# A change to a kernel

A Trainium2 kernel in raw Bass. Each change is traced through the code before it is run; then its result is given, and at the end why.

## The inputs

From the reference program:

~~~python
kernel_name = 'mk_conv_preact_d2_conv_nchw512_1294a0'
~~~

The reference program's inputs, by name, type and shape:

~~~text
x: float32 [2, 512, 64, 64]
L0_conv_ln_w: float32 [512]
L0_conv_ln_b: float32 [512]
L0_conv_in_proj_w: float32 [2048, 512]
L0_conv_conv_w: float32 [1024, 4]
L0_conv_conv_b: float32 [1024]
L0_conv_x_proj_w: float32 [64, 1024]
L0_conv_dt_proj_w: float32 [1024, 32]
L0_conv_dt_proj_b: float32 [1024]
L0_conv_A_log: float32 [1024, 16]
L0_conv_D_skip: float32 [1024]
L0_conv_out_proj_w: float32 [512, 1024]
L1_conv_m: float32 [1024, 512]
~~~

## The kernel

This version passes the check below. Parts that the changes do not touch are left out, as marked.

~~~python
from contextlib import ExitStack
import concourse.bass as bass
from concourse import mybir
F32 = mybir.dt.float32
F32R = mybir.dt.float32r
U32 = mybir.dt.uint32
ALU = mybir.AluOpType
ACT = mybir.ActivationFunctionType
AXX = mybir.AxisListType.X
P = 128
NB = 2
L = 64 * 64
T = 512
NJ = L // T
NG = NB * NJ
DIM = 512
KC = DIM // P
DI = 1024
KD = DI // P
NS = 16
RANK = 32
TAPS = 4
HIST = TAPS - 1
KM = 1024
KK = KM // P
GN_EPS = 1e-5
LN_EPS = 1e-5
NORM_EPS = 1e-12
MEAN_EPS = 1e-6
RATE = 0.999
DELTA, DU, U, Z = range(4)
class Place:
    def __init__(self, nc, ctx, tag):
        self.nc, self.ctx, self.tag = nc, ctx, tag
    def sb(self, name, shape, dt=F32):
        return self.ctx.enter_context(self.nc.sbuf_tensor(f"{self.tag}_{name}", shape, dt))
    def ps(self, name, shape, dt=F32):
        return self.ctx.enter_context(self.nc.psum_tensor(f"{self.tag}_{name}", shape, dt))
    def sem(self, name):
        return self.ctx.enter_context(self.nc.semaphore(f"{self.tag}_{name}"))
def split_matmul(nc, out, lhs, rhs, start, stop):
    nc.tensor.matmul(out, lhs[0], rhs[0], start=start, stop=False)
    nc.tensor.matmul(out, lhs[1], rhs[0], start=False, stop=False)
    return nc.tensor.matmul(out, lhs[0], rhs[1], start=False, stop=stop)
def group_params(nc, tag, keep, stats, scale, shift):
    n = NB * KC
    with ExitStack() as ctx:
# ... lines 48 to 60 left out
        def _(dve):
            for i in range(n):
                nc.vector.bn_aggr(mv[:, i, :], stats[:, i, :, :]).then_inc(step, 1)
            dve.wait_ge(step, n)
            nc.vector.tensor_copy(mean[:], mv[:, :, 0]).then_inc(step, 1)
            dve.wait_ge(mean_ps, 1)
            dve.wait_ge(step, n + 1)
            nc.vector.tensor_tensor(dev[:], mean[:], ps[:, 0, 0:n], ALU.subtract).then_inc(step, 1)
            dve.wait_ge(step, n + 2)
            nc.vector.tensor_tensor(dev[:], dev[:], dev[:], ALU.mult).then_inc(step, 1)
            dve.wait_ge(step, n + 3)
            nc.vector.tensor_tensor(spread[:], dev[:], mv[:, :, 1], ALU.add).then_inc(step, 1)
            dve.wait_ge(std_done, 1)
            nc.vector.reciprocal(scale[:], std[:]).then_inc(step, 1)
            dve.wait_ge(step, n + 5)
            nc.vector.scalar_tensor_tensor(shift[:], ps[:, 0, 0:n], -1.0, scale[:], ALU.mult, ALU.mult).then_inc(step, 1)
            dve.wait_ge(step, n + 6)
        @block.tensor
        def _(pe):
            pe.wait_ge(step, n + 1)
            nc.tensor.matmul(ps[:, 0, 0:n], keep.gavg[:], mean[:], start=True, stop=True).then_inc(mean_ps, 1)
            pe.wait_ge(step, n + 4)
            nc.tensor.matmul(ps[:, 1, 0:n], keep.gavg[:], spread[:], start=True, stop=True).then_inc(var_ps, 1)
        @block.scalar
        def _(act):
            act.wait_ge(var_ps, 1)
            nc.scalar.activation(std[:], ps[:, 1, 0:n], ACT.Sqrt, bias=keep.gn_eps[:, 0:1]).then_inc(std_done, 1)
def setup(nc, keep, d):
    with ExitStack() as ctx:
# ... lines 90 to 110 left out
        def _(sp):
            sp.dma_start(wf[:], d.w_in).then_inc(weights, 16)
            with sp.Fori(0, NB * KC // 4) as i:
                for s in range(4):
                    sp.wait_ge(stats_done, 4 * i + s + 1)
                    sp.dma_start(xt[:, s, :], x_rows[4 * i + s]).then_inc(x_tile[s], 16)
        @block.gpsimd
        def _(pool):
            for dst, src in ((keep.ident, d.ident), (keep.gavg, d.gavg), (lnw, d.ln_w), (lnb, d.ln_b), (alog, d.a_log),
                             (keep.conv_w, d.conv_w), (keep.conv_b, d.conv_b), (keep.dskip, d.d_skip), (keep.w_xp, d.w_xp)):
                pool.dma_start(dst[:], src).then_inc(consts, 16)
            pool.dma_start(keep.w_dt[0:RANK, :], d.w_dt).then_inc(consts, 16)
            pool.dma_start(keep.w_dt[RANK:RANK + 1, :], d.b_dt).then_inc(consts, 16)
        @block.scalar
        def _(act):
            act.wait_ge(consts, 16 * n_const)
            nc.scalar.activation(alog[:], alog[:], ACT.Exp).then_inc(exp_done, 1)
            act.wait_ge(scaled, KC)
            nc.scalar.activation(keep.w_in[0][:], wf[:], ACT.Copy).then_inc(high, 1)
        @block.tensor
        def _(pe):
            pe.wait_ge(consts, 16 * n_const)
            pe.wait_ge(weights, 16)
            for m in range(2 * KD):
                for k in range(KC):
                    last = nc.tensor.matmul(bias_ps[:, m:m + 1], wf[:, k, m * P:(m + 1) * P], lnb[:, k:k + 1],
                                            start=(k == 0), stop=(k == KC - 1))
            last.then_inc(bias_done, 1)
        @block.vector
        def _(dve):
            nc.vector.memset(keep.gn_eps[:], GN_EPS).then_inc(eps_set, 1)
            nc.vector.memset(keep.mean_w[:], 1.0 / DIM).then_inc(eps_set, 1)
            dve.sem_inc(stats_done, 4)
            dve.wait_ge(consts, 16 * n_const)
            dve.wait_ge(weights, 16)
            dve.wait_ge(bias_done, 1)
            nc.vector.tensor_copy(keep.b_in[:], bias_ps[:, 0:2 * KD]).then_inc(rest, 1)
            for k in range(KC):
                nc.vector.tensor_scalar(wf[:, k, :], wf[:, k, :], lnw[:, k:k + 1], None, ALU.mult).then_inc(scaled, 1)
            dve.wait_ge(exp_done, 1)
            nc.vector.tensor_scalar(keep.neg_a[:], alog[:], -1.0, None, ALU.mult).then_inc(rest, 1)
            with dve.Fori(0, NB * KC // 4) as i:
                for s in range(4):
                    dve.wait_ge(x_tile[s], 16 * i + 16)
                    for j in range(NJ):
                        last = nc.vector.bn_stats(keep.stats[:, 4 * i + s, j, :], xt[:, s, j * T:(j + 1) * T])
                    last.then_inc(stats_done, 1)
            dve.wait_ge(high, 1)
            nc.vector.tensor_tensor(keep.w_in[1][:], wf[:], keep.w_in[0][:].bitcast(F32), ALU.subtract).then_inc(rest, 1)
            dve.wait_ge(rest, 3)
            dve.wait_ge(eps_set, 2)
def front(nc, keep, d):
    with ExitStack() as ctx:
        w = Place(nc, ctx, "fr")
        RING = 6
# ... lines 166 to 221 left out
        NQ = 2 * KD + KD
# ... lines 223 to 230 left out
        def _(sp):
            def load(b, j, g):
                sp.wait_ge(s_xl, g + 1)
                sp.dma_start(v[:], x_view[b, j]).then_inc(s_x, 16)
            def prologue(b, g):
                load(b, 0, g)
                load(b, 1, g + 1)
            def main(b, j, ahead):
                g = b * NJ + j
                sp.wait_ge(s_ev, 2 * KD * g + 2 * KD)
                sp.dma_start(d.spill[g][:, :, Z, :], z[:]).then_inc(st_z, 16)
                sp.wait_ge(s_u, KD * g + KD + 2)
                sp.dma_start(d.spill[g][:, :, U, :], u[:]).then_inc(st_u, 16)
                sp.wait_ge(s_bc, g + 2)
                sp.dma_start(d.bc[g], bc[RANK:64, :]).then_inc(st_bc, 16)
                if ahead >= 2:
                    load(b, j + 2, g + 2)
                sp.wait_ge(s_du, KD * g + KD + KD)
                sp.dma_start(d.spill[g][:, :, DU, :], du[:]).then_inc(st_du, 16)
                sp.dma_start(d.spill[g][:, :, DELTA, :], delta[:]).then_inc(st_dl, 16)
            for s in (st_u, st_z, st_bc, st_dl, st_du):
                sp.sem_inc(s, 16)
            batches(sp, prologue, main, 2)
            for s in (st_u, st_z, st_bc, st_dl, st_du):
                sp.wait_ge(s, 16 * NG + 16)
        @block.gpsimd
        def _(pool):
            def main(b, j, ahead):
                g = b * NJ + j
                for m in range(KD):
                    n = KD * g + m
                    pool.wait_ge(s_rl, n + 1 + KD)
                    pool.wait_ge(s_c, n + 1)
                    nc.gpsimd.tensor_tensor(delta[:, m, :], delta[:, m, :], u1[:, m % 2, :],
                                            ALU.subtract).then_inc(s_rc, 1)
                pool.wait_ge(s_ln, g + 1)
                pool.wait_ge(st_du, 16 * g + 16)
                for m in range(KD):
                    n = KD * g + m
                    pool.wait_ge(s_rc, n + 3)
                    nc.gpsimd.tensor_tensor(delta[:, m, :], delta[:, m, :], e[:, m, :], ALU.add).then_inc(s_dl, 1)
                    pool.wait_ge(s_dl, n + 1 + KD)
                    nc.gpsimd.tensor_tensor(du[:, m, :], u[:, m, :], delta[:, m, :], ALU.mult).then_inc(s_du, 1)
            pool.sem_inc(s_rc, 2)
            pool.sem_inc(s_dl, KD)
            pool.sem_inc(s_du, KD)
            batches(pool, lambda b, g: None, main)
        @block.scalar
        def _(act):
# ... lines 280 to 286 left out
            def square(g, chunks_done):
                act.wait_ge(s_vc, g + 1)
                act.wait_ge(s_var, g + 1)
                act.wait_ge(s_dl, KD * chunks_done + KD)
                nc.scalar.activation(sq, v[:], ACT.Square).then_inc(s_sq, 1)
            def root(g):
                act.wait_ge(s_var, g + 2)
                act.wait_ge(s_rs, g + 1)
                nc.scalar.activation(sd[:], st_ps[:], ACT.Sqrt, bias=keep.gn_eps[:, 0:1]).then_inc(s_sd, 1)
            def split(g):
                act.wait_ge(s_xn, g + 1)
                nc.scalar.activation(xn[0][:], v[:], ACT.Copy).then_inc(s_xh, 1)
            def prologue(b, g):
                norm_v(b, g)
                square(g, g)
                root(g)
                split(g)
# ... lines 304 to 310 left out
            def main(b, j, ahead):
                g = b * NJ + j
                act.wait_ge(st_z, 16 * g + 16)
                for m in range(KD):
                    q = 2 * m
                    act.wait_ge(s_mm, NQ * g + q + 1)
                    act.wait_ge(s_cv, KD * g + m + 1)
                    nc.scalar.activation(xr[:, m % 2, HIST:], mm[:, q % RING, :], ACT.Identity,
                                         bias=keep.b_in[:, m:m + 1]).then_inc(s_ev, 1)
                    if m:
                        silu_u(g, m - 1)
                    act.wait_ge(s_mm, NQ * g + q + 2)
                    nc.scalar.activation(z[:, m, :], mm[:, (q + 1) % RING, :], ACT.Silu,
                                         bias=keep.b_in[:, KD + m:KD + m + 1]).then_inc(s_ev, 1)
                    if m == 2 and ahead:
                        norm_v(b, g + 1)
                    if m == 5 and ahead:
                        square(g + 1, g)
                silu_u(g, KD - 1)
# ... lines 330 to 337 left out
                for m in range(KD):
                    n = KD * g + m
                    q = 2 * KD + m
                    act.wait_ge(s_mm, NQ * g + q + 1)
                    act.wait_ge(s_dl, n + 1)
                    nc.scalar.activation(e[:, m, :], mm[:, q % RING, :], ACT.Abs).then_inc(s_ab, 1)
# ... lines 344 to 347 left out
                    nc.scalar.activation(e[:, m, :], e[:, m, :], ACT.Exp, scale=-1.0).then_inc(s_e, 1)
                    if m == 2 and ahead:
                        split(g + 1)
                act.wait_ge(s_c, KD * g + KD)
# ... lines 352 to 357 left out
            batches(act, prologue, main)
        @block.tensor
        def _(pe):
            def mean(g):
                pe.wait_ge(s_v, g + 1)
                pe.wait_ge(s_rs, g + 1)
                for k in range(KC):
                    last = nc.tensor.matmul(st_ps[:], keep.mean_w[:], v[:, k, :], start=(k == 0), stop=(k == KC - 1))
                last.then_inc(s_mu, 1)
            def var(g):
                pe.wait_ge(s_sq, g + 1)
                for k in range(KC):
                    last = nc.tensor.matmul(st_ps[:], keep.mean_w[:], sq[:, k, :], start=(k == 0), stop=(k == KC - 1))
                last.then_inc(s_var, 1)
            def prologue(b, g):
                mean(g)
                var(g)
            def bank_free(g, q):
                if RING <= q < RING + 2 * KD:
                    pe.wait_ge(s_ev, 2 * KD * g + q - RING + 1)
                else:
                    past = KD * g + (q + KD - RING if q < RING else KD + q - 2 * KD - RING) + 1
                    pe.wait_ge(s_ab, past)
                    pe.wait_ge(s_rl, past)
            def main(b, j, ahead):
                g = b * NJ + j
                pe.wait_ge(s_xh, g + 1)
                pe.wait_ge(s_xl, g + 2)
                for q in range(2 * KD):
                    if q == 7 and ahead:
                        mean(g + 1)
                    if q == 13 and ahead:
                        var(g + 1)
                    bank_free(g, q)
                    col = (q // 2 + (q % 2) * KD) * P
                    for k in range(KC):
                        last = split_matmul(nc, mm[:, q % RING, :], [part[:, k, col:col + P] for part in keep.w_in],
                                            [part[:, k, :] for part in xn], k == 0, k == KC - 1)
                    last.then_inc(s_mm, 1)
                pe.wait_ge(s_dt, g + 1)
                pe.wait_ge(s_bc, g + 1)
                for m in range(KD):
                    pe.wait_ge(s_u, KD * g + m + 3)
                    last = nc.tensor.matmul(xd_ps[:], keep.w_xp[:, m, :], u[:, m, :], start=(m == 0), stop=(m == KD - 1))
                last.then_inc(s_xd, 1)
                pe.wait_ge(s_dt, g + 2)
                for m in range(KD):
                    q = 2 * KD + m
                    bank_free(g, q)
                    nc.tensor.matmul(mm[:, q % RING, :], keep.w_dt[:, m * P:(m + 1) * P], dt[:], start=True,
                                     stop=True).then_inc(s_mm, 1)
            pe.sem_inc(s_var, 1)
            pe.wait_ge(s_one, 1)
            batches(pe, prologue, main)
        @block.vector
        def _(dve):
            nc.vector.memset(dt[RANK:RANK + 1, :], 1.0).then_inc(s_one, 1)
            dve.sem_inc(s_rs, 1)
            dve.sem_inc(s_xl, 1)
            dve.sem_inc(s_cs, 1)
            dve.sem_inc(s_cv, 2)
            def over_blocks(t):
                return t[:].rearrange("p (k t) -> p k t", k=1).broadcast_to([P, KC, T])
            def centre(g):
                dve.wait_ge(s_mu, g + 1)
                nc.vector.tensor_tensor(v[:], v[:], over_blocks(st_ps), ALU.subtract).then_inc(s_vc, 1)
            def normalise(g):
                dve.wait_ge(s_sd, g + 1)
                nc.vector.reciprocal(rs[:], sd[:]).then_inc(s_rs, 1)
                dve.wait_ge(s_rs, g + 2)
                nc.vector.tensor_tensor(v[:], v[:], over_blocks(rs), ALU.mult).then_inc(s_xn, 1)
            def split(g):
                dve.wait_ge(s_xh, g + 1)
                nc.vector.tensor_tensor(xn[1][:], v[:], xn[0][:].bitcast(F32), ALU.subtract).then_inc(s_xl, 1)
            def prologue(b, g):
                nc.vector.memset(hist[:], 0.0).then_inc(s_zero, 1)
                centre(g)
                normalise(g)
                split(g)
                dve.wait_ge(s_zero, b + 1)
            def conv(g, m):
                n = KD * g + m
                base = 5 * n + 1
                slot = m % 2
                dve.wait_ge(s_ev, 2 * n + 1)
                dve.wait_ge(s_cs, 5 * KD * g + 1)
                nc.vector.tensor_copy(xr[:, slot, 0:HIST], hist[:, m, :]).then_inc(s_cs, 1)
                dve.wait_ge(s_cs, base + 1)
                dve.wait_ge(s_u, n + 1)
                nc.vector.tensor_scalar(acc[:, slot, :], xr[:, slot, 0:T], keep.conv_w[:, m, 0:1],
                                        keep.conv_b[:, m:m + 1], ALU.mult, ALU.add).then_inc(s_cs, 1)
                nc.vector.tensor_copy(hist[:, m, :], xr[:, slot, T:T + HIST]).then_inc(s_cs, 1)
                for i in range(1, TAPS):
                    dve.wait_ge(s_cs, base + 2 + (i if i > 1 else 0))
                    last = nc.vector.scalar_tensor_tensor(acc[:, slot, :], xr[:, slot, i:i + T], keep.conv_w[:, m, i:i + 1],
                                                          acc[:, slot, :], ALU.mult, ALU.add)
                    last.then_inc(s_cs if i < TAPS - 1 else s_cv, 1)
            def rounding_error(g, m):
                n = KD * g + m
                slot = m % 2
                dve.wait_ge(s_e, n + 1)
                dve.wait_ge(s_rc, n + 1)
                nc.vector.tensor_scalar(u1[:, slot, :], e[:, m, :], 1.0, None, ALU.add).then_inc(s_u1, 1)
                dve.wait_ge(s_u1, n + 1)
                nc.vector.scalar_tensor_tensor(u1[:, slot, :], u1[:, slot, :], 1.0, e[:, m, :], ALU.subtract,
                                               ALU.subtract).then_inc(s_c, 1)
            def main(b, j, ahead):
                g = b * NJ + j
                for m in range(KD):
                    conv(g, m)
                    if m == 3 and ahead:
                        centre(g + 1)
                if ahead:
                    normalise(g + 1)
                for m in range(KD):
                    rounding_error(g, m)
                    if m == 3 and ahead:
                        split(g + 1)
            batches(dve, prologue, main)
def scan(nc, keep, d):
    NQ = NS // 4
    NC = KD * NQ
    with ExitStack() as ctx:
        w = Place(nc, ctx, "sc")
        b_all = w.sb("b_all", [P, NS, T])
        c_all = w.sb("c_all", [P, NS, T])
        blk = w.sb("blk", [P, 4, 4, T])
        da = w.sb("da", [P, 2, 4, T])
        dbu = w.sb("dbu", [P, 2, 4, T])
        h = w.sb("h", [P, 2, 4, T])
        hc = w.sb("hc", [P, 2, 4, T])
        state = w.sb("state", [P, KD, NS])
        e0 = w.sb("e0", [P, 2, NS])
        carry = w.sb("carry", [P, 2, NS])
        yg = w.sb("yg", [P, 2, T])
        w_out = w.sb("w_out", [P, KD, DIM])
        skip = w.sb("skip", [P, KD, P])
        x_res = w.sb("x_res", [P, KC, T])
        y_ps = w.ps("y_ps", [P, 2, T])
        o_ps = w.ps("o_ps", [P, KC, T])
        s_w = w.sem("w_out_loaded")
        s_skip = w.sem("skip_made")
        s_b = [w.sem(f"b_loaded{q}") for q in range(NQ)]
        s_c = [w.sem(f"c_loaded{q}") for q in range(NQ)]
        s_blk = [w.sem(f"block_loaded{i}") for i in range(4)]
        s_x = w.sem("x_loaded")
        s_zero = w.sem("state_zeroed")
        s_gap = w.sem("decay_gap_zeroed")
        s_da = w.sem("da_done")
        s_dbu = w.sem("dbu_done")
        s_h = w.sem("h_done")
        s_st = w.sem("state_kept")
        s_e0 = w.sem("e0_done")
        s_car = w.sem("carry_done")
        s_first = w.sem("first_column_done")
        s_hc = w.sem("hc_done")
        s_acc = w.sem("hc_summed")
        s_y = w.sem("y_done")
        s_yg = w.sem("gated")
        s_op = w.sem("projected")
        s_res = w.sem("x1_done")
        s_add = w.sem("x1_summed")
        st_x1 = w.sem("x1_stored")
        block = ctx.enter_context(nc.Block())
        x_view = d.x.rearrange("b (k p) (j r) w -> b j p k (r w)", p=P, j=NJ)
        def chunks(eng, body, before=None):
            for b in range(NB):
                if before:
                    before(b)
                body(b, 0, b * NJ, (b - 1, NJ - 1) if b else None)
                with eng.Fori(1, NJ) as j:
                    body(b, j, b * NJ + j, (b, j - 1))
        @block.sync
        def _(sp):
            sp.sem_inc(st_x1, 16)
            sp.dma_start(w_out[:], d.w_out).then_inc(s_w, 16)
            def block_in(g, i):
                sp.wait_ge(s_yg, KD * g + i + 1)
                sp.dma_start(blk[:, i % 4], d.spill[g][:, i]).then_inc(s_blk[i % 4], 16)
            def first_loads(g):
                for i in range(3):
                    block_in(g, i)
                    if i == 0:
                        for q in range(NQ):
                            rows = slice(4 * q, 4 * q + 4)
                            for t, s_t, used, at in ((b_all, s_b, s_dbu, 0), (c_all, s_c, s_hc, NS)):
                                sp.wait_ge(used, NC * g + q + 1)
                                if t is b_all:
                                    sp.wait_ge(s_first, NC * g + q + 1)
                                src = d.bc[g][at + 4 * q:at + 4 * q + 4, :].rearrange("(a n) t -> a n t", a=1)
                                sp.dma_start(t[:, rows, :], src.broadcast_to([P, 4, T])).then_inc(s_t[q], 16)
            def store(g):
                sp.wait_ge(s_res, KC * g + KC + 1)
                sp.dma_start(d.x1[g], x_res[:]).then_inc(st_x1, 16)
            def body(b, j, before, more):
                g = b * NJ + j
                for i in range(3, KD):
                    block_in(g, i)
                    if i == 4 and before:
                        store(g - 1)
                    if i == 5:
                        sp.wait_ge(st_x1, 16 * g + 16)
                        sp.dma_start(x_res[:], x_view[b, j]).then_inc(s_x, 16)
                if more:
                    first_loads(g + 1)
            first_loads(0)
            for b in range(NB):
                body(b, 0, b > 0, True)
                with sp.Fori(1, NJ - 1) as j:
                    body(b, j, True, True)
                body(b, NJ - 1, True, b < NB - 1)
            store(NG - 1)
            sp.wait_ge(st_x1, 16 * NG + 16)
        @block.gpsimd
        def _(pool):
            pool.sem_inc(s_dbu, NQ)
            def body(b, j, g, past):
                for i in range(KD):
                    pool.wait_ge(s_blk[i % 4], 32 * g + 16 * (i // 4) + 16)
                    for q in range(NQ):
                        n = NC * g + NQ * i + q
                        if i == 0:
                            pool.wait_ge(s_b[q], 16 * g + 16)
                        pool.wait_ge(s_h, n + 1)
                        du = blk[:, i % 4, DU:DU + 1, 1:].broadcast_to([P, 4, T - 1])
                        nc.gpsimd.tensor_tensor(dbu[:, q % 2, :, 1:], b_all[:, 4 * q:4 * q + 4, 1:], du,
                                                ALU.mult).then_inc(s_dbu, 1)
            chunks(pool, body)
        @block.scalar
        def _(act):
            def keep_state(k):
                i, q = divmod(k, NQ)
                nc.scalar.activation(state[:, i, 4 * q:4 * q + 4], h[:, k % 2, :, T - 1], ACT.Copy).then_inc(s_st, 1)
            def first_decay(g, i):
                act.wait_ge(s_blk[i % 4], 32 * g + 16 * (i // 4) + 16)
                act.wait_ge(s_car, KD * g + i + 1)
                nc.scalar.activation(e0[:, i % 2, :], keep.neg_a[:, i * NS:(i + 1) * NS], ACT.Exp,
                                     scale=blk[:, i % 4, DELTA, 0:1]).then_inc(s_e0, 1)
            def body(b, j, g, past):
                first_decay(g, 0)
                for k in range(NC):
                    i, q = divmod(k, NQ)
                    act.wait_ge(s_h, NC * g + k + 1)
                    if k >= 2:
                        keep_state(k - 2)
                    elif past:
                        keep_state(NC - 2 + k)
                    for r in range(4):
                        c = i * NS + 4 * q + r
                        last = nc.scalar.activation(da[:, k % 2, r, 1:], blk[:, i % 4, DELTA, 1:], ACT.Exp,
                                                    scale=keep.neg_a[:, c:c + 1])
                    last.then_inc(s_da, 1)
                    if q == 0 and i < KD - 1:
                        first_decay(g, i + 1)
            act.sem_inc(s_st, 2)
            chunks(act, body)
        @block.tensor
        def _(pe):
            pe.sem_inc(s_acc, 2)
            pe.sem_inc(s_op, 2)
            pe.wait_ge(s_w, 16)
            pe.wait_ge(s_skip, KD)
            def project(g, i):
                n = KD * g + i
                pe.wait_ge(s_yg, n + 5)
                if i == 0:
                    pe.wait_ge(s_res, KC * g + 1)
                for m in range(KC):
                    last = nc.tensor.matmul(o_ps[:, m, :], w_out[:, i, m * P:(m + 1) * P], yg[:, i % 2, :],
                                            start=(i == 0), stop=(i == KD - 1))
                last.then_inc(s_op, 1)
            def body(b, j, g, past):
                for i in range(KD):
                    n = KD * g + i
                    pe.wait_ge(s_blk[i % 4], 32 * g + 16 * (i // 4) + 16)
                    pe.wait_ge(s_yg, n + 3)
                    nc.tensor.matmul(y_ps[:, i % 2, :], skip[:, i, :], blk[:, i % 4, U, :], start=True, stop=False)
                    for q in range(NQ):
                        pe.wait_ge(s_hc, NC * g + NQ * i + q + 1 + NQ)
                        for r in range(4):
                            last = nc.tensor.matmul(y_ps[:, i % 2, :], keep.ident[:], hc[:, q % 2, r, :],
                                                    start=False, stop=(q == NQ - 1 and r == 3))
                        last.then_inc(s_acc, 1)
                        if q == 2 and i == 0 and past:
                            project(g - 1, KD - 1)
                        if q == 3 and i:
                            project(g, i - 1)
            chunks(pe, body)
            project(NG - 1, KD - 1)
        @block.vector
        def _(dve):
            for i in range(KD):
                nc.vector.tensor_scalar(skip[:, i, :], keep.ident[:], keep.dskip[:, i:i + 1], None,
                                        ALU.mult).then_inc(s_skip, 1)
            dve.sem_inc(s_h, 2)
            dve.sem_inc(s_car, 2)
            dve.sem_inc(s_first, NQ)
            nc.vector.memset(da[:, :, :, 0], 0.0).then_inc(s_gap, 1)
            dve.wait_ge(s_gap, 1)
            dve.sem_inc(s_hc, NQ)
            dve.sem_inc(s_yg, 4)
            dve.sem_inc(s_res, 1)
            def before(b):
                dve.wait_ge(s_st, b * NJ * NC + 2)
                dve.wait_ge(s_car, KD * NJ * b + 2)
                nc.vector.memset(state[:], 0.0).then_inc(s_zero, 1)
                dve.wait_ge(s_zero, b + 1)
            def gate(g, i):
                n = KD * g + i
                dve.wait_ge(s_acc, NC * g + NQ * i + NQ + 2)
                dve.wait_ge(s_op, n + 1)
                nc.vector.tensor_tensor(yg[:, i % 2, :], y_ps[:, i % 2, :], blk[:, i % 4, Z, :],
                                        ALU.mult).then_inc(s_yg, 1)
            def residual(g, b, j, m):
                dve.wait_ge(s_x, 16 * g + 16)
                dve.wait_ge(s_op, KD * g + KD + 2)
                nc.vector.tensor_tensor(x_res[:, m, :], x_res[:, m, :], o_ps[:, m, :], ALU.add).then_inc(s_add, 1)
                dve.wait_ge(s_add, KC * g + m + 1)
                nc.vector.bn_stats(keep.stats[:, b * KC + m, j, :], x_res[:, m, :]).then_inc(s_res, 1)
            def body(b, j, g, past):
                def carry_in(i):
                    dve.wait_ge(s_e0, KD * g + i + 1)
                    nc.vector.tensor_tensor(carry[:, i % 2, :], e0[:, i % 2, :], state[:, i, :], ALU.mult).then_inc(s_car, 1)
                def first_column(k):
                    i, q = divmod(k, NQ)
                    n = NC * g + k
                    dve.wait_ge(s_h, n + 1)
                    dve.wait_ge(s_car, KD * g + i + 3)
                    if i == 0:
                        dve.wait_ge(s_b[q], 16 * g + 16)
                    nc.vector.scalar_tensor_tensor(dbu[:, k % 2, :, 0], b_all[:, 4 * q:4 * q + 4, 0],
                                                   blk[:, i % 4, DU, 0:1], carry[:, i % 2, 4 * q:4 * q + 4],
                                                   ALU.mult, ALU.add).then_inc(s_first, 1)
                def recur(k):
                    n = NC * g + k
                    dve.wait_ge(s_first, n + 1 + NQ)
                    dve.wait_ge(s_da, n + 1)
                    dve.wait_ge(s_dbu, n + 1 + NQ)
                    dve.wait_ge(s_st, n + 1)
                    dve.wait_ge(s_hc, n - 1 + NQ)
                    flat = [t[:, k % 2].rearrange("p r t -> p (r t)") for t in (h, da, dbu)]
                    nc.vector.tensor_tensor_scan(*flat, 0.0, ALU.mult, ALU.add).then_inc(s_h, 1)
                def weigh(k):
                    i, q = divmod(k, NQ)
                    n = NC * g + k
                    dve.wait_ge(s_h, n + 3)
                    if i == 0:
                        dve.wait_ge(s_c[q], 16 * g + 16)
                    dve.wait_ge(s_acc, n + 1)
                    nc.vector.tensor_tensor(hc[:, k % 2], h[:, k % 2], c_all[:, 4 * q:4 * q + 4, :],
                                            ALU.mult).then_inc(s_hc, 1)
                carry_in(0)
                first_column(0)
                for k in range(NC):
                    recur(k)
                    if k % NQ == 2 and k < NC - NQ:
                        carry_in(k // NQ + 1)
                    if k < NC - 1:
                        first_column(k + 1)
                    if k:
                        weigh(k - 1)
                    if k == 2 and past:
                        gate(g - 1, KD - 1)
                    if k in (4, 5) and past:
                        residual(g - 1, *past, 2 * k - 8)
                        residual(g - 1, *past, 2 * k - 7)
                    if k % NQ == 2 and k > NQ:
                        gate(g, k // NQ - 1)
                weigh(NC - 1)
            chunks(dve, body, before)
            gate(NG - 1, KD - 1)
            for m in range(KC):
                residual(NG - 1, NB - 1, NJ - 1, m)
            dve.wait_ge(s_res, KC * NG + 1)
def memory_setup(nc, keep, d):
    with ExitStack() as ctx:
        w = Place(nc, ctx, "ms")
        mn = w.sb("mn", [P, KK, DIM])
        sq = w.sb("sq", [P, DIM])
        norm = w.sb("norm", [P, KK])
        tr = w.ps("tr", [P, 2, T])
        loads = w.sem("loads")
        s_sq = w.sem("squares")
        s_root = w.sem("root")
        step = w.sem("step")
        s_mn = w.sem("scaled")
        s_tr = w.sem("transposed")
        s_hi = w.sem("high")
        s_lo = w.sem("low")
        block = ctx.enter_context(nc.Block())
        HALVES = [(c, f) for c in range(KC) for f in range(KM // T)]
        PER = T // P
        @block.sync
        def _(sp):
            sp.dma_start(keep.m[:], d.m.rearrange("(k p) c -> p k c", p=P)).then_inc(loads, 16)
            sp.dma_start(keep.iota[:], d.iota.broadcast_to([P, KM])).then_inc(loads, 16)
        @block.scalar
        def _(act):
            act.wait_ge(loads, 32)
            for k in range(KK):
                if k:
                    act.wait_ge(s_sq, k)
                nc.scalar.activation(sq[:], keep.m[:, k, :], ACT.Square, accum_out=norm[:, k:k + 1]).then_inc(s_sq, 1)
            act.wait_ge(s_sq, KK)
            nc.scalar.activation(norm[:], norm[:], ACT.Sqrt).then_inc(s_root, 1)
            for n, (c, f) in enumerate(HALVES):
                act.wait_ge(s_tr, n + 1)
                nc.scalar.activation(keep.mt[0][:, c, f * T:(f + 1) * T], tr[:, n % 2, :], ACT.Copy).then_inc(s_hi, 1)
        @block.tensor
        def _(pe):
            pe.sem_inc(s_lo, 2)
            pe.wait_ge(s_mn, KK)
            for n, (c, f) in enumerate(HALVES):
                pe.wait_ge(s_lo, n + 1)
                for i in range(PER):
                    last = nc.tensor.transpose(tr[:, n % 2, i * P:(i + 1) * P], mn[:, f * PER + i, c * P:(c + 1) * P],
                                               keep.ident[:])
                last.then_inc(s_tr, 1)
        @block.vector
        def _(dve):
            dve.wait_ge(s_root, 1)
            nc.vector.tensor_scalar(norm[:], norm[:], NORM_EPS, None, ALU.max).then_inc(step, 1)
            dve.wait_ge(step, 1)
            nc.vector.reciprocal(norm[:], norm[:]).then_inc(step, 1)
            dve.wait_ge(step, 2)
            for k in range(KK):
                nc.vector.tensor_scalar(mn[:, k, :], keep.m[:, k, :], norm[:, k:k + 1], None, ALU.mult).then_inc(s_mn, 1)
            for n, (c, f) in enumerate(HALVES):
                cols = slice(f * T, (f + 1) * T)
                dve.wait_ge(s_hi, n + 1)
                nc.vector.tensor_tensor(keep.mt[1][:, c, cols], tr[:, n % 2, :], keep.mt[0][:, c, cols].bitcast(F32),
                                        ALU.subtract).then_inc(s_lo, 1)
            dve.wait_ge(s_lo, len(HALVES) + 2)
def assign(nc, keep, d):
    TT = T // P
    with ExitStack() as ctx:
        w = Place(nc, ctx, "as")
        x1 = w.sb("x1", [P, KC, T])
        v = w.sb("v", [P, KC, T])
        vp = [w.sb("v_hi", [P, KC, T], F32R), w.sb("v_lo", [P, KC, T], F32R)]
        xt = [w.sb("xt_hi", [P, TT, DIM], F32R), w.sb("xt_lo", [P, TT, DIM], F32R)]
        sq = w.sb("sq", [P, DIM])
        ss = w.sb("ss", [P, TT])
        nrm = w.sb("nrm", [P, TT])
        rn = w.sb("rn", [P, TT])
        top = w.sb("top", [P, TT, 8])
        nb = w.sb("nb", [P, TT])
        idx = w.sb("idx", [P, TT, 8], U32)
        idxf = w.sb("idxf", [P, TT])
        oh = w.sb("oh", [P, TT, KM], F32R)
        e = w.sb("e", [P, 2, KM])
        es = w.sb("es", [P, TT])
        er = w.sb("er", [P, TT])
        et = w.sb("et", [P, KK, T])
        sc_ps = w.ps("sc_ps", [P, 2, KM])
        tr_ps = w.ps("tr_ps", [P, 2, T])
        sum_ps = w.ps("sum_ps", [P, 2, T])
        s_x = w.sem("x1_loaded")
        s_v = w.sem("v_done")
        s_vh = w.sem("v_hi_done")
        s_vl = w.sem("v_lo_done")
        s_tr = w.sem("transposed")
        s_xh = w.sem("xt_hi_done")
        s_ss = w.sem("squares")
        s_xl = w.sem("xt_lo_done")
        s_nr = w.sem("norm_done")
        s_cl = w.sem("norm_clamped")
        s_rn = w.sem("rn_done")
        s_sc = w.sem("scored")
        s_top = w.sem("top_done")
        s_nb = w.sem("bias_done")
        s_ix = w.sem("index_done")
        s_if = w.sem("index_float")
        s_oh = w.sem("onehot_done")
        s_ex = w.sem("exp_done")
        s_er = w.sem("exp_sum_inverted")
        s_en = w.sem("softmax_done")
        s_et = w.sem("softmax_turned")
        s_sp = w.sem("sums_done")
        s_ad = w.sem("sums_added")
        s_ct = w.sem("counted")
        s_zc = w.sem("count_zeroed")
        s_zs = w.sem("sums_zeroed")
        st_e = w.sem("softmax_stored")
        block = ctx.enter_context(nc.Block())
        NTR = 3 * TT
        def batches(eng, prologue, main, peeled=1):
            for b in range(NB):
                prologue(b, b * NJ)
                with eng.Fori(0, NJ - peeled) as j:
                    main(b, b * NJ + j, peeled)
                for j in range(NJ - peeled, NJ):
                    main(b, b * NJ + j, NJ - 1 - j)
        @block.sync
        def _(sp):
            def load(g):
                sp.dma_start(x1[:], d.x1[g]).then_inc(s_x, 16)
            def prologue(b, g):
                load(g)
                sp.wait_ge(s_v, g + 1)
                load(g + 1)
            def main(b, g, ahead):
                if ahead >= 1:
                    sp.wait_ge(s_v, g + 2)
                if ahead >= 2:
                    load(g + 2)
                sp.wait_ge(s_et, 2 * TT * g + 2 * TT + 1)
                sp.dma_start(d.soft[g], et[:]).then_inc(st_e, 16)
            sp.sem_inc(st_e, 16)
            batches(sp, prologue, main, 2)
            sp.wait_ge(st_e, 16 * NG + 16)
        @block.gpsimd
        def _(pool):
            nc.gpsimd.memset(keep.count[:], 0.0).then_inc(s_zc, 1)
            pool.wait_ge(s_zc, 1)
            def main(b, g, ahead):
                for s in range(TT):
                    n = TT * g + s
                    pool.wait_ge(s_oh, n + 3)
                    pool.wait_ge(s_ct, n + 1)
                    nc.gpsimd.tensor_tensor(keep.count[:], keep.count[:], oh[:, s, :].bitcast(F32),
                                            ALU.add).then_inc(s_ct, 1)
            pool.sem_inc(s_ct, 1)
            batches(pool, lambda b, g: None, main)
            pool.wait_ge(s_ct, TT * NG + 1)
        @block.scalar
        def _(act):
# ... lines 885 to 893 left out
            def split(g):
                act.wait_ge(s_v, g + 1)
                act.wait_ge(s_sc, TT * g + 1)
                nc.scalar.activation(vp[0][:], v[:], ACT.Copy).then_inc(s_vh, 1)
# ... lines 898 to 940 left out
            def prologue(b, g):
                norm_v(b, g)
                split(g)
# ... lines 944 to 946 left out
            batches(act, prologue, main)
        @block.tensor
        def _(pe):
            def turn_exp(g, s):
                pe.wait_ge(s_en, TT * g + s + 1)
                for f in range(2):
                    r = TT + 2 * s + f
                    if r - 2 < TT:
                        pe.wait_ge(s_xl, TT * g + r - 1)
                    else:
                        pe.wait_ge(s_et, 2 * TT * g + r - TT)
                    for i in range(4):
                        k = 4 * f + i
                        last = nc.tensor.transpose(tr_ps[:, r % 2, i * P:(i + 1) * P], e[:, s % 2, k * P:(k + 1) * P],
                                                   keep.ident[:])
                    last.then_inc(s_tr, 1)
            def main(b, g, ahead):
                pe.wait_ge(s_v, g + 1)
                pe.wait_ge(s_et, 2 * TT * g + 1)
                for s in range(TT):
                    if s >= 2:
                        pe.wait_ge(s_xl, TT * g + s - 1)
                    for k in range(KC):
                        last = nc.tensor.transpose(tr_ps[:, s % 2, k * P:(k + 1) * P], v[:, k, s * P:(s + 1) * P],
                                                   keep.ident[:])
                    last.then_inc(s_tr, 1)
                pe.wait_ge(s_vh, g + 1)
                pe.wait_ge(s_vl, g + 2)
                for s in range(TT):
                    n = TT * g + s
                    pe.wait_ge(s_ex, n + 1)
                    pe.wait_ge(s_oh, n + 1)
                    for f in range(KM // T):
                        cols = slice(f * T, (f + 1) * T)
                        for k in range(KC):
                            last = split_matmul(nc, sc_ps[:, s % 2, cols], [t[:, k, s * P:(s + 1) * P] for t in vp],
                                                [t[:, k, cols] for t in keep.mt], k == 0, k == KC - 1)
                    last.then_inc(s_sc, 1)
                    if s >= 2:
                        turn_exp(g, s - 2)
                pe.wait_ge(s_oh, TT * g + TT + 2)
                pe.wait_ge(s_xl, TT * g + TT)
                for k in range(KK):
                    pe.wait_ge(s_ad, KK * g + k + 1)
                    for s in range(TT):
                        nc.tensor.matmul(sum_ps[:, k % 2, :], oh[:, s, k * P:(k + 1) * P], xt[0][:, s, :],
                                         start=(s == 0), stop=False)
                        last = nc.tensor.matmul(sum_ps[:, k % 2, :], oh[:, s, k * P:(k + 1) * P], xt[1][:, s, :],
                                                start=False, stop=(s == TT - 1))
                    last.then_inc(s_sp, 1)
                    if k in (1, 3):
                        turn_exp(g, TT - 2 + k // 2)
            pe.sem_inc(s_tr, 1)
            pe.sem_inc(s_sc, 1)
            pe.sem_inc(s_sp, 1)
            batches(pe, lambda b, g: None, main)
        @block.vector
        def _(dve):
# ... lines 1005 to 1010 left out
            def split(g):
                dve.wait_ge(s_vh, g + 1)
                nc.vector.tensor_tensor(vp[1][:], v[:], vp[0][:].bitcast(F32), ALU.subtract).then_inc(s_vl, 1)
# ... lines 1014 to 1035 left out
            def main(b, g, ahead):
# ... lines 1037 to 1051 left out
                for k in range(KK):
                    n = KK * g + k
                    dve.wait_ge(s_sp, n + 2)
                    nc.vector.tensor_tensor(keep.sums[:, k, :], keep.sums[:, k, :], sum_ps[:, k % 2, :],
                                            ALU.add).then_inc(s_ad, 1)
                    if k == 2 and ahead:
                        split(g + 1)
            batches(dve, lambda b, g: split(g), main)
            dve.wait_ge(s_ad, KK * NG + 2)
def readout(nc, keep, d):
    with ExitStack() as ctx:
# ... lines 1063 to 1068 left out
        x1 = w.sb("x1", [P, 2, KC, T])
        o_ps = w.ps("o_ps", [P, 2, KC, T])
        s_step = w.sem("step")
        s_one = w.sem("ones_set")
# ... lines 1073 to 1085 left out
        def chunks(eng, body):
            with eng.Fori(0, NG // 2) as i:
                for u in range(2):
                    body(2 * i + u, u, i)
        @block.gpsimd
        def _(pool):
            def body(g, u, i):
                pool.wait_ge(s_el, g + 1)
                pool.dma_start(et[:, u], d.soft[g]).then_inc(s_e[u], 16)
                pool.wait_ge(s_st[u], 16 * i + 16)
                pool.dma_start(x1[:, u], d.x1[g]).then_inc(s_x[u], 16)
            chunks(pool, body)
        @block.sync
        def _(sp):
            for u in range(2):
                sp.sem_inc(s_st[u], 16)
            for b in range(NB):
                with sp.Fori(0, NJ // 2) as i:
                    for u in range(2):
                        j = 2 * i + u
                        sp.wait_ge(s_r, KC * (b * NJ + j) + 3 * KC)
                        sp.dma_start(out_view[b, j], x1[:, u]).then_inc(s_st[u], 16)
            for u in range(2):
                sp.wait_ge(s_st[u], 16 * NG // 2 + 16)
        @block.scalar
        def _(act):
            act.wait_ge(s_nm, KK)
            nc.scalar.activation(nm[0][:], keep.m[:], ACT.Copy).then_inc(s_nh, 1)
            def body(g, u, i):
                act.wait_ge(s_e[u], 16 * i + 16)
                act.wait_ge(s_o, KC * g + KC)
                nc.scalar.activation(ep[0][:, u], et[:, u], ACT.Copy).then_inc(s_eh, 1)
            chunks(act, body)
        @block.tensor
        def _(pe):
            pe.sem_inc(s_o, 2 * KC)
            pe.wait_ge(s_one, 1)
            for k in range(KK):
                last = nc.tensor.matmul(o_ps[:, 0, 0, k:k + 1], keep.count[:, k * P:(k + 1) * P], ones[:],
                                        start=True, stop=True)
            last.then_inc(s_cnt, 1)
            pe.wait_ge(s_nl, 1)
            def body(g, u, i):
                pe.wait_ge(s_eh, g + 1)
                pe.wait_ge(s_el, g + 3)
                for m in range(KC):
                    pe.wait_ge(s_r, KC * g + m + 1)
                    for k in range(KK):
                        last = split_matmul(nc, o_ps[:, u, m, :], [t[:, k, m * P:(m + 1) * P] for t in nm],
                                            [t[:, u, k, :] for t in ep], k == 0, k == KK - 1)
                    last.then_inc(s_o, 1)
            chunks(pe, body)
        @block.vector
        def _(dve):
            dve.sem_inc(s_r, 2 * KC)
            dve.sem_inc(s_el, 2)
            nc.vector.memset(ones[:], 1.0).then_inc(s_one, 1)
            nc.vector.tensor_scalar(keep.m[:], keep.m[:], RATE, None, ALU.mult).then_inc(s_step, 1)
            dve.wait_ge(s_cnt, 1)
            nc.vector.tensor_scalar(share[:], o_ps[:, 0, 0, 0:KK], MEAN_EPS, None, ALU.add).then_inc(s_step, 1)
            dve.wait_ge(s_step, 2)
            nc.vector.reciprocal(share[:], share[:]).then_inc(s_step, 1)
            dve.wait_ge(s_step, 3)
            nc.vector.tensor_scalar(share[:], share[:], 1.0 - RATE, None, ALU.mult).then_inc(s_step, 1)
            dve.wait_ge(s_step, 4)
            for k in range(KK):
                nc.vector.scalar_tensor_tensor(keep.m[:, k, :], keep.sums[:, k, :], share[:, k:k + 1], keep.m[:, k, :],
                                               ALU.mult, ALU.add).then_inc(s_nm, 1)
            dve.wait_ge(s_nh, 1)
            nc.vector.tensor_tensor(nm[1][:], keep.m[:], nm[0][:].bitcast(F32), ALU.subtract).then_inc(s_nl, 1)
            def split(g, u):
                dve.wait_ge(s_eh, g + 1)
                nc.vector.tensor_tensor(ep[1][:, u], et[:, u], ep[0][:, u].bitcast(F32), ALU.subtract).then_inc(s_el, 1)
            def residual(g, u, i):
                dve.wait_ge(s_x[u], 16 * i + 16)
                for m in range(KC):
                    dve.wait_ge(s_o, KC * g + m + 1 + 2 * KC)
                    nc.vector.tensor_tensor(x1[:, u, m, :], x1[:, u, m, :], o_ps[:, u, m, :], ALU.add).then_inc(s_r, 1)
            split(0, 0)
            with dve.Fori(0, NG // 2 - 1) as i:
                for u in range(2):
                    split(2 * i + u + 1, 1 - u)
                    residual(2 * i + u, u, i)
            split(NG - 1, 1)
            residual(NG - 2, 0, NG // 2 - 1)
            residual(NG - 1, 1, NG // 2 - 1)
class Names:
    pass
def program(nc, d):
    d.spill = nc.dram_tensor("spill", (NG, P, KD, 4, T), F32).ap()
    d.bc = nc.dram_tensor("bc", (NG, 2 * NS, T), F32).ap()
    d.x1 = nc.dram_tensor("x1", (NG, P, KC, T), F32).ap()
    d.soft = nc.dram_tensor("soft", (NG, P, KK, T), F32).ap()
    keep = Names()
    with ExitStack() as all_phases:
        w = Place(nc, all_phases, "keep")
        keep.ident = w.sb("ident", [P, P])
        keep.gavg = w.sb("gavg", [P, P])
        keep.gn_eps = w.sb("gn_eps", [P, 1])
        keep.stats = w.sb("stats", [P, NB * KC, NJ, 6])
        keep.scale = w.sb("scale", [P, NB * KC])
        keep.shift = w.sb("shift", [P, NB * KC])
# ... lines 1188 to 1217 left out
def kernel(**inputs):
# ... lines 1219 to 1224 left out
    arrays = {
        "x": a["x"],
        "m": a["m"],
        "w_in": rows(a["in_proj_w"].T),
        "w_out": rows(a["out_proj_w"].T),
        "w_xp": rows(a["x_proj_w"].T),
        "w_dt": a["dt_proj_w"].T,
# ... lines 1232 to 1237 left out
        "a_log": rows(a["A_log"]).reshape(P, -1),
        "ident": np.eye(P, dtype=np.float32),
        "gavg": ((channel[:, None] // 16 == channel[None, :] // 16) / np.float32(16)).astype(np.float32),
        "iota": np.arange(KM, dtype=np.float32)[None, :],
    }
    nc = bacc.Bacc("TRN2", target_bir_lowering=False, num_devices=1)
    d = Names()
    sent = {}
    for name, value in arrays.items():
        value = np.ascontiguousarray(value)
        sent[f"in_{name}"] = value
        d.__dict__[name] = nc.dram_tensor(f"in_{name}", value.shape, mybir.dt.from_np(value.dtype), kind="ExternalInput").ap()
    d.out = nc.dram_tensor("out", (NB, DIM, 64, 64), F32, kind="ExternalOutput").ap()
# ... lines 1251 to 1254 left out
~~~

## The check

Each version is built for the chip and then run in the instruction-level simulator with its race detector on. The run must end, and the outputs must be finite and agree with the reference within bounds. A version can fail by a data race, a semaphore race, a deadlock, NaN or inf, wrong values, a read of memory that it has not written, or a refusal by the build. The simulator fills memory that was never written with NaN and refuses most reads of bytes that still belong to an earlier tile.

## Change 1, to the kernel above

~~~diff
--- before.py
+++ after.py
@@ -547,7 +547,7 @@
                                 src = d.bc[g][at + 4 * q:at + 4 * q + 4, :].rearrange("(a n) t -> a n t", a=1)
                                 sp.dma_start(t[:, rows, :], src.broadcast_to([P, 4, T])).then_inc(s_t[q], 16)
             def store(g):
-                sp.wait_ge(s_res, KC * g + KC + 1)
+                sp.wait_ge(s_res, KC * g + 2 * KC)
                 sp.dma_start(d.x1[g], x_res[:]).then_inc(st_x1, 16)
             def body(b, j, before, more):
                 g = b * NJ + j
@@ -614,36 +614,37 @@
         @block.tensor
         def _(pe):
             pe.sem_inc(s_acc, 2)
-            pe.sem_inc(s_op, 2)
+            pe.sem_inc(s_op, 2 * KC)
             pe.wait_ge(s_w, 16)
             pe.wait_ge(s_skip, KD)
-            def project(g, i):
-                n = KD * g + i
-                pe.wait_ge(s_yg, n + 5)
+            def project(g, i, m):
+                if m == 0:
+                    pe.wait_ge(s_yg, KD * g + i + 5)
                 if i == 0:
-                    pe.wait_ge(s_res, KC * g + 1)
-                for m in range(KC):
-                    last = nc.tensor.matmul(o_ps[:, m, :], w_out[:, i, m * P:(m + 1) * P], yg[:, i % 2, :],
-                                            start=(i == 0), stop=(i == KD - 1))
-                last.then_inc(s_op, 1)
+                    pe.wait_ge(s_res, KC * g + m + 1)
+                nc.tensor.matmul(o_ps[:, m, :], w_out[:, i, m * P:(m + 1) * P], yg[:, i % 2, :],
+                                 start=(i == 0), stop=(i == KD - 1)).then_inc(s_op, 1)
             def body(b, j, g, past):
-                for i in range(KD):
+                for k in range(NC):
+                    i, q = divmod(k, NQ)
                     n = KD * g + i
-                    pe.wait_ge(s_blk[i % 4], 32 * g + 16 * (i // 4) + 16)
-                    pe.wait_ge(s_yg, n + 3)
-                    nc.tensor.matmul(y_ps[:, i % 2, :], skip[:, i, :], blk[:, i % 4, U, :], start=True, stop=False)
-                    for q in range(NQ):
-                        pe.wait_ge(s_hc, NC * g + NQ * i + q + 1 + NQ)
-                        for r in range(4):
-                            last = nc.tensor.matmul(y_ps[:, i % 2, :], keep.ident[:], hc[:, q % 2, r, :],
-                                                    start=False, stop=(q == NQ - 1 and r == 3))
-                        last.then_inc(s_acc, 1)
-                        if q == 2 and i == 0 and past:
-                            project(g - 1, KD - 1)
-                        if q == 3 and i:
-                            project(g, i - 1)
+                    if q == 0:
+                        pe.wait_ge(s_blk[i % 4], 32 * g + 16 * (i // 4) + 16)
+                        pe.wait_ge(s_yg, n + 3)
+                        nc.tensor.matmul(y_ps[:, i % 2, :], skip[:, i, :], blk[:, i % 4, U, :], start=True, stop=False)
+                    pe.wait_ge(s_hc, NC * g + k + 1 + NQ)
+                    for r in range(4):
+                        last = nc.tensor.matmul(y_ps[:, i % 2, :], keep.ident[:], hc[:, q % 2, r, :],
+                                                start=False, stop=(q == NQ - 1 and r == 3))
+                    last.then_inc(s_acc, 1)
+                    late, m = divmod(k - 7, KC)
+                    if late >= 0:
+                        project(g, late, m)
+                    elif past:
+                        project(g - 1, KD + late, m)
             chunks(pe, body)
-            project(NG - 1, KD - 1)
+            for k in range(NC, NC + 7):
+                project(NG - 1, *divmod(k - 7, KC))
         @block.vector
         def _(dve):
             for i in range(KD):
@@ -656,7 +657,7 @@
             dve.wait_ge(s_gap, 1)
             dve.sem_inc(s_hc, NQ)
             dve.sem_inc(s_yg, 4)
-            dve.sem_inc(s_res, 1)
+            dve.sem_inc(s_res, KC)
             def before(b):
                 dve.wait_ge(s_st, b * NJ * NC + 2)
                 dve.wait_ge(s_car, KD * NJ * b + 2)
@@ -665,12 +666,12 @@
             def gate(g, i):
                 n = KD * g + i
                 dve.wait_ge(s_acc, NC * g + NQ * i + NQ + 2)
-                dve.wait_ge(s_op, n + 1)
+                dve.wait_ge(s_op, KC * n + KC)
                 nc.vector.tensor_tensor(yg[:, i % 2, :], y_ps[:, i % 2, :], blk[:, i % 4, Z, :],
                                         ALU.mult).then_inc(s_yg, 1)
             def residual(g, b, j, m):
                 dve.wait_ge(s_x, 16 * g + 16)
-                dve.wait_ge(s_op, KD * g + KD + 2)
+                dve.wait_ge(s_op, KC * (KD * g + KD - 1) + m + 1 + 2 * KC)
                 nc.vector.tensor_tensor(x_res[:, m, :], x_res[:, m, :], o_ps[:, m, :], ALU.add).then_inc(s_add, 1)
                 dve.wait_ge(s_add, KC * g + m + 1)
                 nc.vector.bn_stats(keep.stats[:, b * KC + m, j, :], x_res[:, m, :]).then_inc(s_res, 1)
@@ -718,9 +719,8 @@
                         weigh(k - 1)
                     if k == 2 and past:
                         gate(g - 1, KD - 1)
-                    if k in (4, 5) and past:
-                        residual(g - 1, *past, 2 * k - 8)
-                        residual(g - 1, *past, 2 * k - 7)
+                    if 5 <= k < 5 + KC and past:
+                        residual(g - 1, *past, k - 5)
                     if k % NQ == 2 and k > NQ:
                         gate(g, k // NQ - 1)
                 weigh(NC - 1)
@@ -728,7 +728,7 @@
             gate(NG - 1, KD - 1)
             for m in range(KC):
                 residual(NG - 1, NB - 1, NJ - 1, m)
-            dve.wait_ge(s_res, KC * NG + 1)
+            dve.wait_ge(s_res, KC * NG + KC)
 def memory_setup(nc, keep, d):
     with ExitStack() as ctx:
         w = Place(nc, ctx, "ms")
~~~

### Trace

1. The hunks, in order:
   - `store(g)` in SP now waits `s_res >= KC*g + 2*KC`, guarding `x_res`.
   - PE: the `s_op` preset goes from 2 to `2*KC`. `project(g, i, m)` does one matmul into `o_ps[:, m]` with one `s_op` increment. The body is flattened over k in 0..31, and projection m of block i is issued at step 7+4i+m, spilling into the next chunk. Seven trailing projections follow `chunks`.
   - DVE: the `s_res` preset goes from 1 to `KC`.
   - `gate` waits `s_op >= KC*n+KC`. `residual` waits for its own m.
   - The residuals move from k=4,5 (two each) to k=5..8 (one each).
   - The final wait becomes `s_res >= KC*NG+KC`.

   No buffer, shape or PSUM allocation changes.

2. Schedule of projections, from `late, m = divmod(k - 7, KC)`.
   - k=0: divmod(-7,4) = (-2,1), so `project(g-1, 6, 1)`. k=1 and 2 give (6,2) and (6,3). k=3..6 give (7,0..3).
   - k=7 gives (0,0), k=10 gives (0,3), k=15 gives (2,0), k=31 gives (6,0).
   - Each chunk therefore issues 25 of its 32 projections, and the next chunk issues the other 7, in ascending order.
   - In chunk 0 `past` is None, so k=0..6 issue nothing. At b=1, j=0, `past` is (0, NJ-1), and g-1 = 7 is right.
   - The tail k=32..38 gives (6,1) to (7,3).

   Every (i,m) is issued exactly once, with `start` at i=0 and `stop` at i=7.

3. Does the accumulation in `o_ps` survive the interleaving? `o_ps` is [128,4,512] fp32, so each m fills 2048 bytes, one bank. `y_ps[:, i%2]` uses two other banks. The Trainium skill says a `start` matmul clears written-bits over the whole 2 KiB bank it writes and no other. The `start` of `project(g,0,0)` thus leaves banks 1..3 alone, and the `start` of the skip matmul touches only its `y_ps` bank. Groups stay one per bank, so the sums are intact.

4. Can a gate overwrite `yg` while later projections still read it? Slot i%2 of gate n was last read by `project` n-2, whose four parts are numbered 4(n-2)..4(n-2)+3. With the preset 8, completion of the last gives 8+4(n-1) = 4n+4. The gate waits `KC * n + KC`.
   - n=0 asks 4 and n=1 asks 8, both met by the preset. n=2 asks 12, which is all of projection 0.
   - n=127 asks 512, which is projections 0..125 complete.

   All increments sit on PE matmuls, which the Trainium skill says complete in program order, so the count names the exact matmul. The reuse is closed.

5. Does every projection see its `yg`? m=0 waits `s_yg >= KD*g+i+5`. With preset 4, that is gate (g,i) complete. m=1..3 come later on the same PE queue without a wait. For i=6 the m=1..3 parts run in the next chunk, still behind m=0. The slot cannot change in between by step 4. Closed for the split across the loop edge as well.

6. Is `o_ps[m]` read before it is finished, or restarted while being read? The residual of chunk c waits `4*(8c+7)+m+1+8`. The preset 8 plus the ordinal 4*(8c+7)+m+1 of the `stop` matmul is exactly that. For c=0, m=0 it is 37; for c=15, m=3 it is 520, the grand total of 8+512.

   The restart `project(g,0,m)` waits `s_res >= KC*g+m+1`. With preset 4, chunk g-1's residual m brings 4+4(g-1)+m+1 = 4g+m+1. For g=0 the largest value asked is 4, the preset. `s_res` is raised by `bn_stats`, which follows `dve.wait_ge(s_add, KC * g + m + 1)`, so the add that read the bank has finished. While DVE reads bank m, PE may write bank m+1; different banks do not collide. Race and bank conflict are both excluded here.

7. `x_res`: `store(g)` asks 4g+8 = 4+4(g+1), which is all four `bn_stats` of chunk g. For g=15 this is 68, the final value 4+64, also asked by DVE's last wait. The reload of `x_res` still waits `st_x1`, and `residual` still waits `s_x`. The old constant `KC*g+KC+1` belonged to preset 1 and has been moved consistently.

8. Deadlock between DVE and PE, by DVE iteration in chunk g:
   - PE step k needs `weigh(k)`, issued at DVE iteration k+1.
   - Gate n at global iteration 4n+6 needs `project` n-2, last part at PE step 4(n-2)+10 = 4n+2, hence `weigh` at iteration 4n+3. This is earlier.
   - PE step 4n+7 needs gate n, from iteration 4n+6. The gate itself needs `s_acc` only through step 4n+3, where PE does projection (n-1,0), needing gate n-1 from iteration 4n+2. No ring.
   - `gate(g-1,7)` at k=2 needs `project(g-1,5)`, last at step 30 of the previous chunk.
   - Residual m at iteration 5+m needs PE step 3+m, hence `weigh(3+m)` at iteration 4+m. At k=6 the order is residual 1, then gate 0; residual 1 needs step 4 only.
   - `project(g,0,m)` at step 7+m needs residual m at iteration 5+m. `weigh(k)` waits for accumulation k-2, so DVE up to iteration 8 asks at most step 5, before any such wait.

9. Deadlock through SP: `store(g-1)` follows `block_in(g,4)`, which needs gate (g,0) at iteration 6. The store now holds SP until residual 3, iteration 8. Does DVE need block 5 by then? Up to k=8, DVE, ACT and Pool use blocks 0..3; ACT's `first_decay(g,i+1)` at k=8 wants block 3. `block_in(g,5)` waits for gate 1 at k=10 anyway. Nothing before k=8 waits for SP's later loads.

   At the end, the trailing gate on DVE needs `project(15,5)`, done at step 30. PE's tail then waits for that gate at (7,0), and the residuals follow. The chain runs forward.

10. Semaphore order: `s_op` is raised only by PE, `s_res` only by DVE, `s_acc` as before. No clear is added. `skip` is still waited for once before the loop and the U block at q=0, and `hc` at each k with `NC*g+k+1+NQ`, equal to the old `NQ*i+q` form. Operands are those of the old matmul, so legality is unchanged.

11. Weighing: no fault found. The riskiest access is the restart of `o_ps[:, m]` by `project(g,0,m)` against the residual's read. It is closed by `pe.wait_ge(s_res, KC * g + m + 1)` with preset `KC`. The left-out lines do not touch this phase's semaphores as printed. The forecast is a pass.

Verdict before the run: it passes the check (chance of passing: 94 in 100).

### Result

The version passed the check.

## Why change 1 passed

A near version deadlocked:

~~~text
DeadlockException: Deadlock detected!
simulate(): machine quiescent with 52 timeline(s) still parked — deadlock:
  core 0 I-3936: parked on SemWait { wait: SyncWait { sync_type: semaphore, id: 179, ant_name: Some("sc_gated"), wait_mode: sem_ge_imm, wait_value: Some(7), wait_reg: None }, receive_overhead_ns: 0 }
  core 0 I-4434: parked on SemWait { wait: SyncWait { sync_type: semaphore, id: 171, ant_name: Some("sc_h_done"), wait_mode: sem_ge_imm, wait_value: Some(16), wait_reg: None }, receive_overhead_ns: 35 }
[cut]
~~~

From that version to this one:

~~~diff
--- before.py
+++ after.py
@@ -548,5 +548,5 @@
                                 sp.dma_start(t[:, rows, :], src.broadcast_to([P, 4, T])).then_inc(s_t[q], 16)
             def store(g):
-                sp.wait_ge(s_res, KC * g + KC + 1)
+                sp.wait_ge(s_res, KC * g + 2 * KC)
                 sp.dma_start(d.x1[g], x_res[:]).then_inc(st_x1, 16)
             def body(b, j, before, more):
@@ -658,5 +658,5 @@
             dve.sem_inc(s_hc, NQ)
             dve.sem_inc(s_yg, 4)
-            dve.sem_inc(s_res, 1)
+            dve.sem_inc(s_res, KC)
             def before(b):
                 dve.wait_ge(s_st, b * NJ * NC + 2)
@@ -729,5 +729,5 @@
             for m in range(KC):
                 residual(NG - 1, NB - 1, NJ - 1, m)
-            dve.wait_ge(s_res, KC * NG + 1)
+            dve.wait_ge(s_res, KC * NG + KC)
 def memory_setup(nc, keep, d):
     with ExitStack() as ctx:
~~~

The riskiest point is the restart of each `o_ps[:, m]` bank. Every part of `project(g, 0, m)` now waits `pe.wait_ge(s_res, KC * g + m + 1)`. In chunk 0 no residual precedes it, so the waits for 1 to 4 must be met by the preset alone; `dve.sem_inc(s_res, KC)` supplies 4. For later chunks the same count means residual m of chunk g-1 has finished. The rule comes from the code: where no increment can come before the first-trip waits, the preset must cover the largest of them.

The near version kept `dve.sem_inc(s_res, 1)`. PE, at k=8, would stop at `project(0, 0, 1)`, which wants 2 while `s_res` is 1. `s_acc` then stands at 2+9 = 11. Gates 0 and 1 pass, asking 6 and 10, so `sc_gated` stops at 6. `weigh(11)` wants 12 and parks DVE after `recur(12)`, so `sc_h_done` stops at 2+13 = 15.

Both printed waits fit. I-3936 wants `sc_gated` 7, likely SP's `block_in(0, 6)`. I-4434 wants `sc_h_done` 16, likely ACT or Pool at k=15. The PE wait itself falls in the cut part of the message.

On a chip. No chip run of this version is shown, and a pass in the simulator leaves that open.

The trace in hindsight. Step 6 decided it: "For g=0 the largest value asked is 4, the preset", which is exactly what the near version lacked.

Step 8 has one false number: "DVE up to iteration 8 asks at most step 5". `weigh(7)` does ask accumulation 5, but residual 3, also at k=8, waits for `project(g-1, 7, 3)`, issued at PE step 6, as the step's own 3+m gives. Step 6 still precedes the first `s_res` wait at step 7, so the conclusion stands.

The pass settles the deadlock doubts of steps 8 and 9 for the simulator. No step rested on left-out lines.

To carry over. When one wait per group is split into one wait per part, check that the semaphore's preset covers the last part's wait on the first trip, where no earlier round has raised it.
